# A change to a kernel

A Trainium2 kernel in Tile for eight cores. Each change is traced through the code before it is run; then its result is given, and at the end why.

## The inputs

From the reference program:

~~~python
kernel_name = 'mk_xattn_ffn_d1_seqx_r4_a1f975'
~~~

The reference program's inputs, by name, type and shape, before any split over the cores:

~~~text
x: bfloat16 [4, 512, 512]
ctx_1024: bfloat16 [4, 512, 256]
L0_xattn_Wq: bfloat16 [512, 512]
L0_xattn_bq: bfloat16 [512]
L0_xattn_Wk: bfloat16 [256, 512]
L0_xattn_bk: bfloat16 [512]
L0_xattn_Wv: bfloat16 [256, 512]
L0_xattn_bv: bfloat16 [512]
L0_xattn_Wkv_dca: bfloat16 [256, 1024]
L0_xattn_bkv_dca: bfloat16 [1024]
L0_xattn_qn_w: bfloat16 [32]
L0_xattn_qn_b: bfloat16 [32]
L0_xattn_kn_w: bfloat16 [32]
L0_xattn_kn_b: bfloat16 [32]
L0_xattn_kn_dca_w: bfloat16 [32]
L0_xattn_kn_dca_b: bfloat16 [32]
L0_xattn_Wo: bfloat16 [512, 512]
L0_xattn_bo: bfloat16 [512]
L0_ffn_gate_w: bfloat16 [64, 512]
L0_ffn_w_gate: bfloat16 [64, 352, 512]
L0_ffn_w_up: bfloat16 [64, 352, 512]
L0_ffn_w_down: bfloat16 [64, 512, 352]
L0_ffn_sh_gate: bfloat16 [704, 512]
L0_ffn_sh_up: bfloat16 [704, 512]
L0_ffn_sh_down: bfloat16 [512, 704]
~~~

## The kernel

This version passes the check below. Parts that the changes do not touch are left out, as marked.

~~~python
from contextlib import ExitStack
import concourse.bass as bass
from concourse import mybir
from concourse.masks import make_identity
BF = mybir.dt.bfloat16
F32 = mybir.dt.float32
I32 = mybir.dt.int32
ALU = mybir.AluOpType
ACTF = mybir.ActivationFunctionType
AX = mybir.AxisListType
RG = [list(range(8))]
CORES = ("core_a", "core_b", "hbm")
D, H, HD, NK, NDCA = 512, 16, 32, 496, 16
NE, F, CAP, FS = 8, 352, 384, 704
NT = 16
FT = [0, 128, F - 128]
# ... lines 17 to 26 left out
def kernel(tc, ins, outs):
    nc = tc.nc
    out = outs[0]
    V, S, G, PE = nc.vector, nc.scalar, nc.gpsimd, nc.tensor
    A = {k.replace("L0_xattn_", "").replace("L0_ffn_", ""): v for k, v in ins.items()}
    ydram = nc.dram_tensor("ydram", [2048 + CAP, D], BF, kind="Internal")
    xall = nc.dram_tensor("xall", [2048, D], BF, kind="Internal")
    with ExitStack() as es:
        cst = es.enter_context(tc.sbuf_pool(name="cst", bufs=1))
        wts = es.enter_context(tc.sbuf_pool(name="wts", bufs=1))
        ptr = es.enter_context(tc.psum_pool(name="ptr", bufs=2))
        S.preload_act_table_set("natural_log_exp_and_others")
        pid = V.partition_id()
        p1 = es.enter_context(ExitStack())
        at = p1.enter_context(tc.sbuf_pool(name="at", bufs=1))
        tmp = p1.enter_context(tc.sbuf_pool(name="tmp", bufs=2))
        brow = at.tile([1, 3072], BF, name="brow")
        def load_bias(eng, nm, o, n):
            eng.dma_start(out=brow[:, o:o + n], in_=A[nm][:].unsqueeze(0))
        cT = at.tile([128, 2, 512], BF, name="cT")
        nc.sync.dma_start_transpose(out=cT[:], in_=A["ctx_1024"][0, :, :])
        wkT = at.tile([128, 8, 256], BF, name="wkT")
        nc.sync.dma_start_transpose(out=wkT[:, 0:4, :], in_=A["Wk"][:, :])
        nc.sync.dma_start_transpose(out=wkT[:, 4:8, :], in_=A["Wv"][:, :])
        xb = at.tile([128, 2, D], BF, name="xb")
        nc.scalar.dma_start(out=xb[:], in_=A["x"][0, :, :].rearrange("(a p) d -> p a d", p=128))
        load_bias(nc.scalar, "bk", 512, 512)
        load_bias(nc.scalar, "bv", 1024, 512)
        wqT = at.tile([128, 4, 512], BF, name="wqT")
        nc.sync.dma_start_transpose(out=wqT[:], in_=A["Wq"][:, :])
        load_bias(nc.scalar, "bq", 0, 512)
        load_bias(nc.scalar, "bkv_dca", 1536, 1024)
        wkv = at.tile([128, 2, 2, D], BF, name="wkv")
        nc.sync.dma_start(out=wkv[:, :, 0, :], in_=A["Wk"][:, :].rearrange("(a p) d -> p a d", p=128))
        nc.sync.dma_start(out=wkv[:, :, 1, :], in_=A["Wv"][:, :].rearrange("(a p) d -> p a d", p=128))
        aff0 = at.tile([6, 32], BF, name="aff0")
        for i, nm in enumerate(("qn_w", "qn_b", "kn_w", "kn_b", "kn_dca_w", "kn_dca_b")):
            nc.gpsimd.dma_start(out=aff0[i:i + 1, :], in_=A[nm][:].unsqueeze(0))
        wdkT = at.tile([128, 4, 256], BF, name="wdkT")
        nc.sync.dma_start_transpose(out=wdkT[:], in_=A["Wkv_dca"][:, 0:512])
        wdc = at.tile([128, 2, 1024], BF, name="wdc")
        nc.sync.dma_start(out=wdc[:, :, 512:1024], in_=A["Wkv_dca"][:, 512:1024].rearrange("(a p) d -> p a d", p=128))
        ident = cst.tile([128, 128], BF, name="ident")
        make_identity(nc, ident[:])
        cmat = at.tile([128, 128], BF, name="cmat")
        G.memset(cmat[:], 0.0)
        for r in range(4):
            G.memset(cmat[32 * r:32 * r + 32, 32 * r:32 * r + 32], -1.0 / HD)
        G.affine_select(out=cmat[:], in_=cmat[:], compare_op=ALU.not_equal, fill=1.0 - 1.0 / HD, base=0, pattern=[[-1, 128]], channel_multiplier=1)
        selk = at.tile([128, 64], BF, name="selk")
        G.memset(selk[:], 0.0)
        G.tensor_copy(selk[0:32, 0:32], cmat[0:32, 0:32])
        G.tensor_copy(selk[64:96, 32:64], cmat[64:96, 64:96])
        ones = cst.tile([128, 128], BF, name="ones")
        V.memset(ones[:], 1.0)
        epsc = cst.tile([128, 2], F32, name="epsc")
        V.memset(epsc[:, 0:1], 1e-5)
        V.memset(epsc[:, 1:2], 1e-6)
        hmn = at.tile([128, 128], BF, name="hmn")
        V.memset(hmn[:], 0.0)
        for r in range(4):
            V.memset(hmn[32 * r:32 * r + 32, 32 * r:32 * r + 32], 1.0 / HD)
        qm = at.tile([128, 4, 4, 256], BF, name="qm")
        V.memset(qm[:], 0.0)
        selj = cst.tile([16, 8, 16], BF, name="selj")
        G.memset(selj[:], 1.0)
        G.affine_select(out=selj[:], in_=selj[:], compare_op=ALU.is_equal, fill=0.0, base=0, pattern=[[0, 8], [1, 16]], channel_multiplier=-1)
        bmask = cst.tile([128, 8, 32], BF, name="bmask")
        G.memset(bmask[:], 1.0)
        G.affine_select(out=bmask[:], in_=bmask[:], compare_op=ALU.is_ge, fill=0.0, base=0, pattern=[[-16, 8], [0, 32]], channel_multiplier=1)
        G.affine_select(out=bmask[:], in_=bmask[:], compare_op=ALU.is_ge, fill=0.0, base=15, pattern=[[16, 8], [0, 32]], channel_multiplier=-1)
        wgT = wts.tile([128, 4, NE * F], BF, name="wgT")
        wuT = wts.tile([128, 4, NE * F], BF, name="wuT")
        wdT = wts.tile([128, 3, NE, D], BF, name="wdT")
        shT = wts.tile([128, 2, 4, FS], BF, name="shT")
        sdT = wts.tile([128, 6, D], BF, name="sdT")
        def load_weights():
            for i, nm in enumerate(("sh_gate", "sh_up")):
                nc.sync.dma_start_transpose(out=shT[:, i, :, :], in_=A[nm][:, :])
            nc.sync.dma_start_transpose(out=sdT[:, 0:5, :], in_=A["sh_down"][:, 0:640])
            nc.sync.dma_start_transpose(out=sdT[:, 5:6, :], in_=A["sh_down"][:, FS - 128:FS])
            for h in range(2):
                for nm, dst in (("w_gate", wgT), ("w_up", wuT)):
                    n = NE * F // 2
                    src = A[nm][:, :, :].flatten_outer_dims()
                    nc.sync.dma_start_transpose(out=dst[:, :, h * n:(h + 1) * n], in_=src[h * n:(h + 1) * n, :])
                src = A["w_down"][:, :, :].flatten_outer_dims()[h * 2048:(h + 1) * 2048, :]
                dv = wdT[:].rearrange("p m e d -> p m (e d)")[:, :, h * 2048:(h + 1) * 2048]
                nc.sync.dma_start_transpose(out=dv[:, 0:2, :], in_=src[:, 0:256])
                nc.sync.dma_start_transpose(out=dv[:, 2:3, :], in_=src[:, F - 128:F])
            G.memset(wdT[0:32, 2, :, :], 0.0)
            G.memset(sdT[0:64, 5, :], 0.0)
        wo = at.tile([128, 4, D], BF, name="wo")
        nc.sync.dma_start(out=wo[:], in_=A["Wo"][:, :].rearrange("(a p) d -> p a d", p=128))
        load_bias(nc.sync, "bo", 2560, 512)
        gT = at.tile([128, 4, 64], BF, name="gT")
        nc.sync.dma_start_transpose(out=gT[:], in_=A["gate_w"][:, :])
        load_weights()
        zero = cst.tile([128, 1, D], BF, name="zero")
        G.memset(zero[:], 0.0)
        def row_norm(dst, src, eps, f32dst=None):
            st = tmp.tile([128, 2, 6], F32, name="st")
            mv = tmp.tile([128, 2, 2], F32, name="mv")
            for a in range(2):
                V.bn_stats(st[:, a, :], src[:, a, :])
                V.bn_aggr(mv[:, a, :], st[:, a, :])
            rs = tmp.tile([128, 2], F32, name="rs")
            ve = tmp.tile([128, 2], F32, name="ve")
            S.activation(ve[:], mv[:, :, 1], ACTF.Ln, bias=epsc[:, 0:1])
            S.activation(rs[:], ve[:], ACTF.Exp, scale=-0.5)
            for a in range(2):
                V.tensor_scalar(dst[:, a, :], src[:, a, :], mv[:, a, 0:1], rs[:, a:a + 1], ALU.subtract, ALU.mult)
        def transpose_rows(dst, src, k0=0):
            ps = ptr.tile([128, 4, 256], BF, name="tr")
            for a in range(2):
# ... lines 142 to 341 stand in the diff
        iot = cst.tile([128, 128], BF, name="iot")
        G.iota(iot[:], pattern=[[1, 128]], base=0, channel_multiplier=0, allow_small_or_imprecise_dtypes=True)
        pcol = cst.tile([128, 1], F32, name="pcol")
        G.iota(pcol[:], pattern=[[0, 1]], base=0, channel_multiplier=1, allow_small_or_imprecise_dtypes=True)
        tcon = cst.tile([128, NT, NE, 3], BF, name="tcon")
        G.iota(tcon[:].rearrange("p t e j -> p t (e j)"), pattern=[[1, NT], [0, NE * 3]], base=1, channel_multiplier=0, allow_small_or_imprecise_dtypes=True)
        jcon = cst.tile([128, 1, 3], F32, name="jcon")
        G.iota(jcon[:, 0, :], pattern=[[1, 3]], base=0, channel_multiplier=0, allow_small_or_imprecise_dtypes=True)
        dumo = cst.tile([128, 3], F32, name="dumo")
# ... lines 351 to 356 stand in the diff
                for kt in range(4):
                    np_ = 128 if kt < 3 else NK - 384
                    PE.matmul(po[a][:, h % 8, :], ptl[:np_, kt, a * 128:(a + 1) * 128], vsb[:np_, kt, h, :], start=(kt == 0), stop=(kt == 3))
        def finish(po, hh):
            for a in range(2):
                rz = tmp.tile([128, 8], F32, name="rz")
                V.reciprocal(rz[:], po[a][:, :, HD])
                cm = tmp.tile([128, 8, HD], F32, name="cm")
                V.tensor_tensor(cm[:], po[a][:, :, 0:HD], rz[:].unsqueeze(2).to_broadcast([128, 8, HD]), ALU.mult)
                V.tensor_tensor(ctx[:, a, hh * 256:(hh + 1) * 256], cm[:].rearrange("p h d -> p (h d)"), cxd[:, a, hh * 256:(hh + 1) * 256], ALU.add)
        prev = None
        po = None
        for h in range(H):
            ps = pb.tile([128, 4, 256], F32, name="big")
            for kt in range(4):
                PE.matmul(ps[:, kt, :], kT[:, h // 4, kt * 128:(kt + 1) * 128], qm[:, h // 4, h % 4, :], start=True, stop=True)
            ptl = tmp.tile([128, 4, 256], BF, name="ptl")
            S.activation(ptl[:], ps[:], ACTF.Exp)
            next(side, None)
            if prev is not None:
                if prev[1] % 8 == 0:
                    po = [pb.tile([128, 8, HD + 1], F32, name="sm") for _ in range(2)]
                pv_head(po, *prev)
                if prev[1] % 8 == 7:
                    finish(po, prev[1] // 8)
            prev = (ptl, h)
        for _ in side:
            pass
        px = []
        for a in range(2):
            p_ = ptr.tile([128, 512], F32, name="tr")
            PE.matmul(p_[:], ident[:], xb[:, a, :], start=True, stop=False, skip_group_check=True)
            PE.matmul(p_[:], ones[0:1, :], brow[:, 2560:3072], start=False, stop=False, skip_group_check=True)
# ... lines 390 to 395 stand in the diff
            with tc.For_i(0, H) as h:
                qh = qf[:, bass.ds(h, 1), :].rearrange("p o t -> p (o t)")
                kb = kT[:, bass.ds(h // 4, 1), :].rearrange("p o t -> p (o t)")
                nm = tmp.tile([128, 2], BF, name="mx")
                ps = pb.tile([128, 2, 512], F32, name="big")
                for a in range(2):
                    PE.matmul(ps[:, a, 0:NK], qh[:, a * 128:(a + 1) * 128], kb[:, 0:NK], start=True, stop=True)
                V.tensor_reduce(nm[:], ps[:, :, 0:NK], AX.X, ALU.max, negate=True)
                pst = pb.tile([1, 256], BF, name="big")
                for a in range(2):
                    PE.transpose(pst[:, a * 128:(a + 1) * 128], nm[:, a:a + 1], ident[:])
                nmT = tmp.tile([1, 256], BF, name="nmT")
                V.tensor_copy(nmT[:], pst[:])
                ps = pb.tile([128, 4, 256], F32, name="big")
                for kt in range(4):
                    PE.matmul(ps[:, kt, :], kb[:, kt * 128:(kt + 1) * 128], qh, start=True, stop=False)
                    PE.matmul(ps[:, kt, :], ones[0:1, :], nmT[:], start=False, stop=True)
                ptl = tmp.tile([128, 4, 256], BF, name="ptl")
                S.activation(ptl[:], ps[:], ACTF.Exp)
                pn = pb.tile([128, 2, HD + 1], F32, name="sm")
                for a in range(2):
                    for kt in range(4):
                        np_ = 128 if kt < 3 else NK - 384
                        PE.matmul(pn[:, a, :], ptl[:np_, kt, a * 128:(a + 1) * 128], vsb[:np_, kt, bass.ds(h, 1), :].rearrange("p o t -> p (o t)"), start=(kt == 0), stop=(kt == 3))
                rz = tmp.tile([128, 2], F32, name="rz2")
                V.reciprocal(rz[:], pn[:, :, HD])
                for a in range(2):
                    V.scalar_tensor_tensor(ctx[:, a, bass.ds(h * HD, HD)], pn[:, a, 0:HD], rz[:, a:a + 1], cxd[:, a, bass.ds(h * HD, HD)], ALU.mult, ALU.add)
        order = es.enter_context(ExitStack())
        order.enter_context(tc.manual_schedule(engines={mybir.EngineType.PE, mybir.EngineType.DVE, mybir.EngineType.Activation}))
        cxT = at.tile([128, 4, 256], BF, name="xaT")
        x1 = wts.tile([128, 2, D], F32, name="x1")
        xn = at.tile([128, 2, D], F32, name="wdc")
        xh = wts.tile([128, 2, D], BF, name="xh")
        xl = at.tile([128, 2, D], BF, name="xl")
        xhT = wts.tile([128, 4, 256], BF, name="xhT")
        xlT = at.tile([128, 4, 256], BF, name="xa")
        w2 = wts.tile([128, 2, 64], BF, name="w2")
        st = tmp.tile([128, 2, 6], F32, name="st")
        mv = tmp.tile([128, 2, 2], F32, name="mv")
        rs = tmp.tile([128, 2], F32, name="rs")
        nb = tmp.tile([128, 2], F32, name="nb")
        pts = []
        for a in range(2):
            pst = pb.tile([128, 4, 128], BF, name="big")
            for k in range(4):
                PE.transpose(pst[:, k, :], ctx[:, a, k * 128:(k + 1) * 128], ident[:])
            pts.append(pst)
        V.tensor_copy(cxT[:, :, 0:128], pts[0][:])
        S.copy(cxT[:, :, 128:256], pts[1][:])
        for a in range(2):
            aa = slice(a * 128, (a + 1) * 128)
            for k in range(4):
                PE.matmul(px[a][:], cxT[:, k, aa], wo[:, k, :], start=False, stop=(k == 3), skip_group_check=True)
        for a in range(2):
            V.bn_stats(st[:, a, :], px[a][:])
            V.bn_aggr(mv[:, a, :], st[:, a, :])
            S.activation(rs[:, a:a + 1], mv[:, a, 1:2], ACTF.Ln, bias=epsc[:, 0:1])
            S.activation(rs[:, a:a + 1], rs[:, a:a + 1], ACTF.Exp, scale=-0.5)
        for a in range(2):
            V.scalar_tensor_tensor(nb[:, a:a + 1], mv[:, a, 0:1], -1.0, rs[:, a:a + 1], ALU.mult, ALU.mult)
            V.tensor_scalar(xh[:, a, :], px[a][:], mv[:, a, 0:1], rs[:, a:a + 1], ALU.subtract, ALU.mult)
            S.activation(xn[:, a, :], px[a][:], ACTF.Identity, bias=nb[:, a:a + 1], scale=rs[:, a:a + 1])
        wall = wts.tile([128, 8, 2, 64], BF, name="wall")
        with tc.collective(replica_groups=RG, shared_outs=[xall[:], wall[:]], sems=2) as cc:
            rx, rw = cc.sems
            cc.remote_dma_broadcast_einops(xall[:].rearrange("(r a p) d -> r p a d", p=128, a=2), xh[:], remote_sem=rx, repeat="R p a d -> S R p a d")
            pl = pb.tile([128, 2, 64], F32, name="sm")
            for a in range(2):
                V.tensor_tensor(xl[:, a, :], xn[:, a, :], xh[:, a, :], ALU.subtract)
            pts = []
            for a in range(2):
                pst = pb.tile([128, 2, 4, 128], BF, name="big")
                for i, src in enumerate((xh, xl)):
                    for k in range(4):
                        PE.transpose(pst[:, i, k, :], src[:, a, k * 128:(k + 1) * 128], ident[:])
                pts.append(pst)
            for a in range(2):
                aa = slice(a * 128, (a + 1) * 128)
                V.tensor_copy(xhT[:, :, aa], pts[a][:, 0])
                S.copy(xlT[:, :, aa], pts[a][:, 1])
            for a in range(2):
                aa = slice(a * 128, (a + 1) * 128)
                for i, t in enumerate((xhT, xlT)):
# ... lines 480 to 482 left out
            for f in range(2):
                pg = pb.tile([128, 2, 512], F32, name="big")
# ... lines 485 to 488 left out
            m8 = tmp.tile([128, 2, 8], F32, name="m8")
            nmx = tmp.tile([128, 2], F32, name="nmx")
            e = tmp.tile([128, 2, 64], F32, name="e")
            zz = tmp.tile([128, 2], F32, name="zz")
            em = tmp.tile([128, 2, 64], F32, name="em")
            s6 = tmp.tile([128, 2], F32, name="s6")
            for a in range(2):
                V.max(m8[:, a, :], pl[:, a, :])
                V.tensor_scalar_mul(nmx[:, a:a + 1], m8[:, a, 0:1], -1.0)
                S.activation(e[:, a, :], pl[:, a, :], ACTF.Exp, bias=nmx[:, a:a + 1], accum_out=zz[:, a:a + 1])
            V.tensor_scalar_max(e[:], e[:], 1e-30)
            for a in range(2):
                V.scalar_tensor_tensor(em[:, a, :], pl[:, a, :], m8[:, a, 5:6], e[:, a, :], ALU.is_ge, ALU.mult, accum_out=s6[:, a:a + 1])
            dn = tmp.tile([128, 2], F32, name="dn")
            V.scalar_tensor_tensor(dn[:], zz[:], 1e-20, s6[:], ALU.mult, ALU.add)
            rn = tmp.tile([128, 2], F32, name="rn")
            V.reciprocal(rn[:], dn[:])
            V.tensor_tensor(w2[:], em[:], rn[:].unsqueeze(2).to_broadcast([128, 2, 64]), ALU.mult)
            cc.remote_dma_broadcast_einops(wall[:], w2[:], remote_sem=rw, repeat="R p a f -> S p R a f")
            for a in range(2):
                S.copy(x1[:, a, :], px[a][:])
            for f in range(2):
                sg = wts.tile([128, 256], BF, name=f"esg{f}")
                S.activation(sg[:], early[f][:, 0, :256], ACTF.Silu)
# ... lines 513 to 519 left out
        V.tensor_scalar(mk[:], wc[:], 0.0, None, ALU.is_gt)
        zer2 = wts.tile([128, 1, D], BF, name="zer2")
        V.memset(zer2[:], 0.0)
        nc.sync.dma_start(out=ydram[:].rearrange("(a p) d -> p a d", p=128), in_=zer2[:].to_broadcast([128, 19, D]))
        for f in range(2):
            V.tensor_tensor(hs[:, f, :], early[f][0][:, :256], early[f][1][:], ALU.mult)
        p1.close()
        ls = es.enter_context(tc.sbuf_pool(name="ls", bufs=1, reuse_waits="tile"))
        lt = es.enter_context(tc.sbuf_pool(name="lt", bufs=2, reuse_waits="tile"))
        lg_ = es.enter_context(tc.sbuf_pool(name="lg_", bufs=4, reuse_waits="tile"))
        pgu = es.enter_context(tc.psum_pool(name="pgu", bufs=1, reuse_waits="tile"))
# ... lines 531 to 540 left out
        for i in range(2):
            V.memset(gts[i][:, 256:], 0.0)
            V.memset(uts[i][:, 256:], 0.0)
            G.memset(hts[i][:], 0.0)
# ... lines 545 to 548 left out
        base = ls.tile([128, 2, D], F32, name="base")
        smul = {}
        def shared_gate_up(f):
# ... lines 552 to 558 left out
            S.activation(sg[:, :256], pg[:, :256], ACTF.Silu)
            smul[f] = (pu, sg)
        def shared_mul(f):
            pu, sg = smul[f]
            V.tensor_tensor(hs[:, f, :], pu[:, :256], sg[:, :256], ALU.mult)
        def shared_down(a):
# ... lines 565 to 567 left out
            V.tensor_tensor(base[:, a, :], po_[:], x1[:, a, :], ALU.add)
# ... lines 569 to 571 left out
        def one_hot(e, mm=True):
            if e not in ohd:
                oh = lt.tile([128, NT, 64, 2], BF, name="oh")
                V.tensor_tensor(oh[:], iot[:].rearrange("p (s b) -> p s b", b=2).unsqueeze(1).to_broadcast([128, NT, 64, 2]),
                                pmd[:, :, e, :].unsqueeze(2).to_broadcast([128, NT, 64, 2]), ALU.is_equal)
# ... lines 577 to 603 left out
        pp = ptr.tile([128, NT, NE], F32, name="tr")
# ... lines 605 to 642 left out
        pc = ptr.tile([1, NE], F32, name="tr")
# ... lines 644 to 660 left out
            ps = ptr.tile([128, 4, 256], BF, name="tr")
# ... lines 662 to 665 left out
            ps = ptr.tile([128, 4, 128], BF, name="tr")
# ... lines 667 to 677 left out
        def gate_up(e, m):
# ... lines 679 to 681 left out
            c0 = e * F + FT[m]
# ... lines 683 to 737 left out
        for i in range(14):
            pw = ptr.tile([128, 512], F32, name="tr")
# ... lines 740 to 747 left out
        with tc.collective(replica_groups=RG, shared_outs=[y8[:], fall[:]], sems=8) as cc:
            sem = cc.sems
            for i, (a, c) in enumerate(pieces):
                cc.remote_dma_broadcast_einops(y8[:, a, :, c], yv[a][:, :, c], remote_sem=sem[i], rearrange="R S p d -> S p R d")
            for i, (a, c) in enumerate(pieces):
# ... lines 753 to 757 left out
                cc.remote_dma_broadcast_einops(fall[:, a, :, c], fin[:, a, c], remote_sem=sem[4 + i], repeat="R p d -> S p R d")
# ... lines 759 to 763 left out
~~~

## The check

Each version is built for the chip and then run in the instruction-level simulator with its race detector on. The run must end, and the outputs must be finite and agree with the reference within bounds. A version can fail by a data race, a semaphore race, a deadlock, NaN or inf, wrong values, a read of memory that it has not written, or a refusal by the build. The simulator fills memory that was never written with NaN and refuses most reads of bytes that still belong to an earlier tile. Tile gives a tile its slot at its first write; tiles of one tag take their slots in the order in which the code first writes them, while other ready work may be reordered; a deadlock over slots is found when the kernel is built.

## Change 1, to the kernel above

~~~diff
--- before.py
+++ after.py
@@ -142,200 +142,6 @@
                 for k in range(4):
                     PE.transpose(ps[:, k, a * 128:(a + 1) * 128], src[:, a, k * 128:(k + 1) * 128], ident[:])
             V.tensor_copy(dst[:], ps[:])
-        pk_ctx = es.enter_context(ExitStack())
-        pk = pk_ctx.enter_context(tc.psum_pool(name="pk", bufs=3))
-        def evac(i, dst, src):
-            if i % 2:
-                V.tensor_copy(dst, src)
-            else:
-                S.copy(dst, src)
-        wkv5 = wkv[:].rearrange("p a f (h t d) -> p a (f h) t d", t=2, d=HD)
-        bkv5 = brow[:, 512:1536].rearrange("o (h t d) -> o h t d", t=2, d=HD)
-        wkc = at.tile([128, 2, H, HD], BF, name="wkc")
-        for k in range(2):
-            ps = pk.tile([128, 512], F32, name="pr")
-            for i in range(8):
-                PE.matmul(ps[:, i * 64:(i + 1) * 64], wkT[:, i, k * 128:(k + 1) * 128], selk[:], start=True, stop=True)
-            evac(k, wkc[:, k, :, :].rearrange("p h d -> p (h d)"), ps[:])
-        bcol = at.tile([128, 12], BF, name="bcol")
-        def bias_cols(c0, rows):
-            ps = ptr.tile([128, 4], F32, name="tr")
-            for i, r in enumerate(rows):
-                PE.matmul(ps[:, i:i + 1], r, ones[0:1, 0:1], start=True, stop=True)
-            V.tensor_copy(bcol[:, c0:c0 + 4], ps[:])
-        bkk = at.tile([1, H, HD], BF, name="bkk")
-        V.tensor_copy(bkk[:], bkv5[:, :, 0, :])
-        bias_cols(0, [bkk[:, 4 * b:4 * b + 4, :] for b in range(4)])
-        xa = at.tile([128, 2, D], BF, name="xa")
-        row_norm(xa, xb, 1e-5)
-        xaT = at.tile([128, 4, 256], BF, name="xaT")
-        transpose_rows(xaT, xa)
-        wqc = at.tile([128, 4, D], BF, name="wq")
-        for k in range(4):
-            ps = pk.tile([128, 512], F32, name="pr" if k % 2 else "va")
-            for b in range(4):
-                PE.matmul(ps[:, b * 128:(b + 1) * 128], wqT[:, b, k * 128:(k + 1) * 128], cmat[:], start=True, stop=True)
-            evac(k, wqc[:, k, :], ps[:])
-        bias_cols(4, [brow[:, b * 128:(b + 1) * 128] for b in range(4)])
-        aff4 = at.tile([6, 4, 32], BF, name="aff4")
-        V.tensor_copy(aff4[:], aff0[:].unsqueeze(1).to_broadcast([6, 4, 32]))
-        psa = ptr.tile([128, 6], BF, name="tr")
-        PE.transpose(psa[:], aff4[:].rearrange("p a b -> p (a b)"), ident[:6, :6])
-        aff = at.tile([128, 6], F32, name="aff")
-        V.tensor_copy(aff[:], psa[:])
-        sc = float(HD) ** -0.5
-        V.tensor_scalar_mul(aff[:, 0:2], aff[:, 0:2], sc)
-        vsb = at.tile([128, 4, H, HD + 1], BF, name="vsb")
-        G.memset(vsb[:, :, :, HD:HD + 1], 1.0)
-        kT = at.tile([128, 4, 512], BF, name="kT")
-        G.memset(kT[:, :, NK:512], 0.0)
-        def head_norm(dst, ps, pv, n, ac):
-            sq = tmp.tile([128, 512], BF, name="hsq")
-            S.square(sq[:, :n], ps)
-            PE.matmul(pv, hmn[:], sq[:, :n], start=True, stop=True)
-            rs = tmp.tile([128, 512], F32, name="hrs")
-            S.activation(rs[:, :n], pv, ACTF.Ln, bias=epsc[:, 1:2])
-            S.activation(rs[:, :n], rs[:, :n], ACTF.Exp, scale=-0.5)
-            kn = tmp.tile([128, 512], BF, name="hkn")
-            V.scalar_tensor_tensor(kn[:, :n], ps, aff[:, ac:ac + 1], rs[:, :n], ALU.mult, ALU.mult)
-            return kn
-        qT = at.tile([128, 4, 256], BF, name="qT")
-        def k_block(b):
-            ps = pk.tile([128, 512], F32, name="pr")
-            pv = pk.tile([128, 512], F32, name="va")
-            for k in range(2):
-                PE.matmul(ps[:], wkc[:, k, 4 * b:4 * b + 4, :], cT[:, k, :], start=(k == 0), stop=False)
-            PE.matmul(ps[:], cmat[:], bcol[:, b:b + 1].to_broadcast([128, 512]), start=False, stop=True)
-            kn = head_norm(None, ps[:], pv[:], 512, 2)
-            V.tensor_scalar(kT[:, b, 0:NK], kn[:, 0:NK], aff[:, 3:4], None, ALU.add)
-        def q_block(b2):
-            ps = pk.tile([128, 512], F32, name="pr")
-            pv = pk.tile([128, 512], F32, name="va")
-            for j in range(2):
-                b = b2 * 2 + j
-                o = ps[:, j * 256:(j + 1) * 256]
-                for k in range(4):
-                    PE.matmul(o, wqc[:, k, b * 128:(b + 1) * 128], xaT[:, k, :], start=(k == 0), stop=False)
-                PE.matmul(o, cmat[:], bcol[:, 4 + b:5 + b].to_broadcast([128, 256]), start=False, stop=True)
-            qn = head_norm(None, ps[:], pv[:], 512, 0)
-            for r in range(4):
-                rr = slice(32 * r, 32 * r + 32)
-                V.tensor_scalar(qm[rr, 2 * b2:2 * b2 + 2, r, :], qn[rr, :].rearrange("p (b t) -> p b t", b=2), aff[rr, 1:2], None, ALU.add)
-            G.tensor_scalar(qT[:, 2 * b2:2 * b2 + 2, :], qn[:].rearrange("p (b t) -> p b t", b=2), aff[:, 1:2], None, ALU.add)
-        for i in (0, 4, 1, 2, 5, 3):
-            k_block(i) if i < 4 else q_block(i - 4)
-        for kt in range(4):
-            np_ = 128 if kt < 3 else NK - 384
-            ps = pk.tile([128, 512], F32, name="pr")
-            for k in range(2):
-                PE.matmul(ps[:np_, :], cT[:, k, kt * 128:kt * 128 + np_], wkv5[:, k, :, 1, :], start=(k == 0), stop=False)
-            PE.matmul(ps[:np_, :], ones[0:1, :np_], bkv5[:, :, 1, :], start=False, stop=True)
-            if kt % 2:
-                V.tensor_copy(vsb[:np_, kt, :, 0:HD], ps[:np_, :].rearrange("p (h d) -> p h d", d=HD))
-            else:
-                S.copy(vsb[:np_, kt, :, 0:HD], ps[:np_, :].rearrange("p (h d) -> p h d", d=HD))
-        pk_ctx.close()
-        pb = p1.enter_context(tc.psum_pool(name="pb", bufs=2, reuse_waits="tile"))
-        flag = at.tile([1, 1], I32, name="flag")
-        cxd = at.tile([128, 2, 512], F32, name="cxd")
-        def side_work():
-            for k in range(2):
-                psw = ptr.tile([128, 512], F32, name="tr")
-                for b in range(4):
-                    PE.matmul(psw[:, b * 128:(b + 1) * 128], wdkT[:, b, k * 128:(k + 1) * 128], cmat[:], start=True, stop=True)
-                V.tensor_copy(wdc[:, k, 0:512], psw[:])
-            wdcc = wdc
-            bias_cols(8, [brow[:, 1536 + b * 128:1536 + (b + 1) * 128] for b in range(4)])
-            yield
-            psd = ptr.tile([128, 2, 64], F32, name="tr")
-            for b in range(4):
-                for k in range(2):
-                    PE.matmul(psd[:, 0, b * 16:(b + 1) * 16], wdcc[:, k, b * 128:(b + 1) * 128], cT[:, k, NK:512], start=(k == 0), stop=False)
-                PE.matmul(psd[:, 0, b * 16:(b + 1) * 16], cmat[:], bcol[:, 8 + b:9 + b].to_broadcast([128, 16]), start=False, stop=True)
-            psv0 = ptr.tile([16, 512], F32, name="tr")
-            for k in range(2):
-                PE.matmul(psv0[:], cT[:, k, NK:512], wdc[:, k, 512:1024], start=(k == 0), stop=False)
-            PE.matmul(psv0[:], ones[0:1, :16], brow[:, 2048:2560], start=False, stop=True)
-            vd = at.tile([16, 512], BF, name="vd")
-            V.tensor_copy(vd[:], psv0[:])
-            sqd = tmp.tile([128, 64], BF, name="sqd")
-            S.square(sqd[:], psd[:, 0, :64])
-            yield
-            PE.matmul(psd[:, 1, :64], hmn[:], sqd[:], start=True, stop=True)
-            rsd = tmp.tile([128, 64], F32, name="rsd")
-            S.activation(rsd[:], psd[:, 1, :64], ACTF.Ln, bias=epsc[:, 1:2])
-            S.activation(rsd[:], rsd[:], ACTF.Exp, scale=-0.5)
-            kdn = tmp.tile([128, 64], BF, name="kdn")
-            V.scalar_tensor_tensor(kdn[:], psd[:, 0, :64], aff[:, 4:5], rsd[:], ALU.mult, ALU.mult)
-            bdk = at.tile([128, 4, 4, 16], BF, name="bdk")
-            G.memset(bdk[:], 0.0)
-            for r in range(4):
-                V.tensor_scalar(bdk[32 * r:32 * r + 32, :, r, :], kdn[32 * r:32 * r + 32, :64].rearrange("p (b j) -> p b j", j=16), aff[32 * r:32 * r + 32, 5:6], None, ALU.add)
-            bdv = at.tile([128, 2, 8, HD], BF, name="bdv")
-            psv = ptr.tile([128, 2, 256], F32, name="tr")
-            for hf in range(2):
-                PE.matmul(psv[:, hf, :], selj[:].rearrange("j h k -> j (h k)"), vd[:, hf * 256:(hf + 1) * 256], start=True, stop=True)
-            for hf in range(2):
-                V.tensor_tensor(bdv[:, hf, :, :], psv[:, hf, :].rearrange("p (h d) -> p h d", d=HD), bmask[:], ALU.mult)
-            yield
-            pss = ptr.tile([128, 2, 256], F32, name="tr")
-            for a in range(2):
-                for b in range(4):
-                    for r in range(4):
-                        PE.matmul(pss[:, a, b * 64 + r * 16:b * 64 + (r + 1) * 16], qm[:, b, r, a * 128:(a + 1) * 128], bdk[:, b, r, :], start=True, stop=True)
-            sd3 = pss[:].rearrange("p a (h j) -> p (a h) j", j=16)
-            yield
-            md = tmp.tile([128, 32], F32, name="md")
-            V.reduce_max(md[:], sd3, AX.X)
-            sd = tmp.tile([128, 32, 16], F32, name="hrs")
-            V.tensor_tensor(sd[:], sd3, md[:].unsqueeze(2).to_broadcast([128, 32, 16]), ALU.subtract)
-            ed = tmp.tile([128, 32, 16], F32, name="hrs")
-            S.activation(ed[:], sd[:], ACTF.Exp)
-            zd = tmp.tile([128, 32], F32, name="zd")
-            V.reduce_sum(zd[:], ed[:], AX.X)
-            rd = tmp.tile([128, 32], F32, name="rd")
-            V.reciprocal(rd[:], zd[:])
-            pd = tmp.tile([128, 32, 16], BF, name="hkn")
-            V.tensor_tensor(pd[:], ed[:], rd[:].unsqueeze(2).to_broadcast([128, 32, 16]), ALU.mult)
-            yield
-            pst = ptr.tile([128, 4, 128], BF, name="tr")
-            pdT = at.tile([128, 4, 128], BF, name="pdT")
-            for g in range(4):
-                PE.transpose(pst[:, g, :], pd[:, g * 8:(g + 1) * 8, :], ident[:])
-            V.tensor_copy(pdT[:], pst[:])
-            yield
-            for a in range(2):
-                psx = ptr.tile([128, 512], F32, name="tr")
-                for hf in range(2):
-                    PE.matmul(psx[:, hf * 256:(hf + 1) * 256], pdT[:, a * 2 + hf, :], bdv[:, hf, :, :], start=True, stop=True)
-                V.tensor_copy(cxd[:, a, :], psx[:])
-            yield
-            sqk = at.tile([128, 4, 512], BF, name="wq")
-            sqq = at.tile([128, 4, 256], BF, name="xl")
-            G.tensor_tensor(sqq[:], qT[:], qT[:], ALU.mult)
-            G.tensor_tensor(sqk[:], kT[:], kT[:], ALU.mult)
-            yield
-            pn = ptr.tile([128, 96], F32, name="tr")
-            hs4 = hmn[:].rearrange("p (r d) -> p r d", d=HD)[:, :, 0]
-            for b in range(4):
-                for a in range(2):
-                    PE.matmul(pn[:, (a * 4 + b) * 4:(a * 4 + b) * 4 + 4], sqq[:, b, a * 128:(a + 1) * 128], hs4, start=True, stop=True)
-                for kt in range(4):
-                    PE.matmul(pn[:, 32 + (kt * 4 + b) * 4:36 + (kt * 4 + b) * 4], sqk[:, b, kt * 128:(kt + 1) * 128], hs4, start=True, stop=True)
-            yield
-            mx = tmp.tile([128, 2], BF, name="mx")
-            V.reduce_max(mx[:, 0:1], pn[:, 0:32], AX.X)
-            V.reduce_max(mx[:, 1:2], pn[:, 32:96], AX.X)
-            yield
-            pmx = ptr.tile([1, 2, 128], BF, name="tr")
-            for i in range(2):
-                PE.transpose(pmx[:, i, :], mx[:, i:i + 1], ident[:])
-            yield
-            m2 = tmp.tile([1, 2], F32, name="m2")
-            V.reduce_max(m2[:], pmx[:], AX.X)
-            V.tensor_scalar(flag[:], m2[:, 0:1], m2[:, 1:2], 70.0 * 70.0 / 1024.0, ALU.mult, ALU.is_gt)
-            yield
-        side = side_work()
         utri = cst.tile([128, 128], BF, name="utri")
         G.memset(utri[:], 1.0)
         G.affine_select(out=utri[:], in_=utri[:], compare_op=ALU.is_gt, fill=0.0, base=0, pattern=[[1, 128]], channel_multiplier=-1)
@@ -351,6 +157,242 @@
         G.iota(dumo[:], pattern=[[128, 3]], base=DUMMY + 128, channel_multiplier=1, allow_small_or_imprecise_dtypes=True)
         pidt = cst.tile([1, 1], BF, name="pidt")
         V.tensor_copy(pidt[:], iot[0:1, bass.ds(pid * 8, 1)])
+        pk_ctx = es.enter_context(ExitStack())
+        pk = pk_ctx.enter_context(tc.psum_pool(name="pk", bufs=3))
+        order1 = es.enter_context(ExitStack())
+        order1.enter_context(tc.manual_schedule(engines={mybir.EngineType.PE, mybir.EngineType.DVE, mybir.EngineType.Activation}))
+        for i in range(12):
+            pw = ptr.tile([128, 512], F32, name="tr")
+            PE.matmul(pw[:], ones[:], ones[:].unsqueeze(1).to_broadcast([128, 4, 128]), start=True, stop=True)
+        wkv5 = wkv[:].rearrange("p a f (h t d) -> p a (f h) t d", t=2, d=HD)
+        bkv5 = brow[:, 512:1536].rearrange("o (h t d) -> o h t d", t=2, d=HD)
+        wkc = at.tile([128, 2, H, HD], BF, name="wkc")
+        wqc = at.tile([128, 4, D], BF, name="wq")
+        bcol = at.tile([128, 12], BF, name="bcol")
+        def evac(i, dst, src):
+            if i % 2:
+                V.tensor_copy(dst, src)
+            else:
+                S.copy(dst, src)
+        def bias_cols(c0, rows):
+            ps = ptr.tile([128, 4], F32, name="tr")
+            for i, r in enumerate(rows):
+                PE.matmul(ps[:, i:i + 1], r, ones[0:1, 0:1], start=True, stop=True)
+            return ps
+        bkk = at.tile([1, H, HD], BF, name="bkk")
+        V.tensor_copy(bkk[:], bkv5[:, :, 0, :])
+        aff4 = at.tile([6, 4, 32], BF, name="aff4")
+        V.tensor_copy(aff4[:], aff0[:].unsqueeze(1).to_broadcast([6, 4, 32]))
+        pbk = bias_cols(0, [bkk[:, 4 * b:4 * b + 4, :] for b in range(4)])
+        xa = at.tile([128, 2, D], BF, name="xa")
+        xst = tmp.tile([128, 2, 6], F32, name="st")
+        xmv = tmp.tile([128, 2, 2], F32, name="mv")
+        for a in range(2):
+            V.bn_stats(xst[:, a, :], xb[:, a, :])
+            V.bn_aggr(xmv[:, a, :], xst[:, a, :])
+        xve = tmp.tile([128, 2], F32, name="ve")
+        xrs = tmp.tile([128, 2], F32, name="rs")
+        S.activation(xve[:], xmv[:, :, 1], ACTF.Ln, bias=epsc[:, 0:1])
+        S.activation(xrs[:], xve[:], ACTF.Exp, scale=-0.5)
+        V.tensor_copy(bcol[:, 0:4], pbk[:])
+        psa = ptr.tile([128, 6], BF, name="tr")
+        PE.transpose(psa[:], aff4[:].rearrange("p a b -> p (a b)"), ident[:6, :6])
+        aff = at.tile([128, 6], F32, name="aff")
+        V.tensor_copy(aff[:], psa[:])
+        sc = float(HD) ** -0.5
+        V.tensor_scalar_mul(aff[:, 0:2], aff[:, 0:2], sc)
+        for k in range(2):
+            ps = pk.tile([128, 512], F32, name="pr")
+            for i in range(8):
+                PE.matmul(ps[:, i * 64:(i + 1) * 64], wkT[:, i, k * 128:(k + 1) * 128], selk[:], start=True, stop=True)
+            evac(k, wkc[:, k, :, :].rearrange("p h d -> p (h d)"), ps[:])
+        for a in range(2):
+            V.tensor_scalar(xa[:, a, :], xb[:, a, :], xmv[:, a, 0:1], xrs[:, a:a + 1], ALU.subtract, ALU.mult)
+        vsb = at.tile([128, 4, H, HD + 1], BF, name="vsb")
+        G.memset(vsb[:, :, :, HD:HD + 1], 1.0)
+        kT = at.tile([128, 4, 512], BF, name="kT")
+        G.memset(kT[:, :, NK:512], 0.0)
+        xaT = at.tile([128, 4, 256], BF, name="xaT")
+        blk = {}
+        def blk_a(i, pool, names):
+            ps = pool.tile([128, 512], F32, name=names[0])
+            if i < 4:
+                for k in range(2):
+                    PE.matmul(ps[:], wkc[:, k, 4 * i:4 * i + 4, :], cT[:, k, :], start=(k == 0), stop=False)
+                PE.matmul(ps[:], cmat[:], bcol[:, i:i + 1].to_broadcast([128, 512]), start=False, stop=True)
+            else:
+                for j in range(2):
+                    b = (i - 4) * 2 + j
+                    o = ps[:, j * 256:(j + 1) * 256]
+                    for k in range(4):
+                        PE.matmul(o, wqc[:, k, b * 128:(b + 1) * 128], xaT[:, k, :], start=(k == 0), stop=False)
+                    PE.matmul(o, cmat[:], bcol[:, 4 + b:5 + b].to_broadcast([128, 256]), start=False, stop=True)
+            sq = tmp.tile([128, 512], BF, name="hsq")
+            S.square(sq[:], ps[:])
+            blk[i] = (ps, sq)
+        def blk_b(i, pool, names):
+            ps, sq = blk[i]
+            pv = pool.tile([128, 512], F32, name=names[1])
+            PE.matmul(pv[:], hmn[:], sq[:], start=True, stop=True)
+            rs = tmp.tile([128, 512], F32, name="hrs")
+            S.activation(rs[:], pv[:], ACTF.Ln, bias=epsc[:, 1:2])
+            S.activation(rs[:], rs[:], ACTF.Exp, scale=-0.5)
+            blk[i] = (ps, rs)
+        def blk_c(i):
+            ps, rs = blk[i]
+            ac = 2 if i < 4 else 0
+            kn = tmp.tile([128, 512], BF, name="hkn")
+            V.scalar_tensor_tensor(kn[:], ps[:], aff[:, ac:ac + 1], rs[:], ALU.mult, ALU.mult)
+            if i < 4:
+                V.tensor_scalar(kT[:, i, 0:NK], kn[:, 0:NK], aff[:, 3:4], None, ALU.add)
+            else:
+                b2 = i - 4
+                for r in range(4):
+                    rr = slice(32 * r, 32 * r + 32)
+                    V.tensor_scalar(qm[rr, 2 * b2:2 * b2 + 2, r, :], kn[rr, :].rearrange("p (b t) -> p b t", b=2), aff[rr, 1:2], None, ALU.add)
+        def v_block(kt):
+            np_ = 128 if kt < 3 else NK - 384
+            ps = pk.tile([128, 512], F32, name="pr")
+            for k in range(2):
+                PE.matmul(ps[:np_, :], cT[:, k, kt * 128:kt * 128 + np_], wkv5[:, k, :, 1, :], start=(k == 0), stop=False)
+            PE.matmul(ps[:np_, :], ones[0:1, :np_], bkv5[:, :, 1, :], start=False, stop=True)
+            evac(kt, vsb[:np_, kt, :, 0:HD], ps[:np_, :].rearrange("p (h d) -> p h d", d=HD))
+        PRVA = ("pr", "va")
+        blk_a(0, pk, PRVA)
+        psx = ptr.tile([128, 4, 256], BF, name="tr")
+        for a in range(2):
+            for k in range(4):
+                PE.transpose(psx[:, k, a * 128:(a + 1) * 128], xa[:, a, k * 128:(k + 1) * 128], ident[:])
+        V.tensor_copy(xaT[:], psx[:])
+        pbk = bias_cols(4, [brow[:, b * 128:(b + 1) * 128] for b in range(4)])
+        for k in range(4):
+            ps = pk.tile([128, 512], F32, name="pr" if k % 2 else "va")
+            for b in range(4):
+                PE.matmul(ps[:, b * 128:(b + 1) * 128], wqT[:, b, k * 128:(k + 1) * 128], cmat[:], start=True, stop=True)
+            evac(k, wqc[:, k, :], ps[:])
+            if k == 0:
+                V.tensor_copy(bcol[:, 4:8], pbk[:])
+        blk_b(0, pk, PRVA)
+        blk_a(4, pk, PRVA)
+        blk_c(0)
+        blk_a(1, pk, PRVA)
+        blk_b(4, pk, PRVA)
+        blk_c(4)
+        v_block(0)
+        blk_b(1, pk, PRVA)
+        v_block(1)
+        blk_c(1)
+        v_block(2)
+        v_block(3)
+        pk_ctx.close()
+        pb = p1.enter_context(tc.psum_pool(name="pb", bufs=2, reuse_waits="tile"))
+        flag = at.tile([1, 1], I32, name="flag")
+        cxd = at.tile([128, 2, 512], F32, name="cxd")
+        def side_work():
+            TR = ("tr", "tr")
+            for i in (2, 5, 3):
+                blk_a(i, ptr, TR)
+                yield
+                blk_b(i, ptr, TR)
+                blk_c(i)
+                yield
+            for k in range(2):
+                psw = ptr.tile([128, 512], F32, name="tr")
+                for b in range(4):
+                    PE.matmul(psw[:, b * 128:(b + 1) * 128], wdkT[:, b, k * 128:(k + 1) * 128], cmat[:], start=True, stop=True)
+                V.tensor_copy(wdc[:, k, 0:512], psw[:])
+            pbk = bias_cols(8, [brow[:, 1536 + b * 128:1536 + (b + 1) * 128] for b in range(4)])
+            V.tensor_copy(bcol[:, 8:12], pbk[:])
+            sqk = at.tile([128, 4, 512], BF, name="wq")
+            sqq = at.tile([128, 4, 256], BF, name="xl")
+            for r in range(4):
+                rr = slice(32 * r, 32 * r + 32)
+                G.tensor_tensor(sqq[rr], qm[rr, :, r, :], qm[rr, :, r, :], ALU.mult)
+            yield
+            psd = ptr.tile([128, 2, 64], F32, name="tr")
+            for b in range(4):
+                for k in range(2):
+                    PE.matmul(psd[:, 0, b * 16:(b + 1) * 16], wdc[:, k, b * 128:(b + 1) * 128], cT[:, k, NK:512], start=(k == 0), stop=False)
+                PE.matmul(psd[:, 0, b * 16:(b + 1) * 16], cmat[:], bcol[:, 8 + b:9 + b].to_broadcast([128, 16]), start=False, stop=True)
+            psv0 = ptr.tile([16, 512], F32, name="tr")
+            for k in range(2):
+                PE.matmul(psv0[:], cT[:, k, NK:512], wdc[:, k, 512:1024], start=(k == 0), stop=False)
+            PE.matmul(psv0[:], ones[0:1, :16], brow[:, 2048:2560], start=False, stop=True)
+            sqd = tmp.tile([128, 64], BF, name="sqd")
+            S.square(sqd[:], psd[:, 0, :])
+            vd = at.tile([16, 512], BF, name="vd")
+            V.tensor_copy(vd[:], psv0[:])
+            V.tensor_tensor(sqk[:, 0:2, :], kT[:, 0:2, :], kT[:, 0:2, :], ALU.mult)
+            yield
+            PE.matmul(psd[:, 1, :], hmn[:], sqd[:], start=True, stop=True)
+            rsd = tmp.tile([128, 64], F32, name="rsd")
+            S.activation(rsd[:], psd[:, 1, :], ACTF.Ln, bias=epsc[:, 1:2])
+            S.activation(rsd[:], rsd[:], ACTF.Exp, scale=-0.5)
+            kdn = tmp.tile([128, 64], BF, name="kdn")
+            V.scalar_tensor_tensor(kdn[:], psd[:, 0, :], aff[:, 4:5], rsd[:], ALU.mult, ALU.mult)
+            bdk = at.tile([128, 4, 4, 16], BF, name="bdk")
+            G.memset(bdk[:], 0.0)
+            for r in range(4):
+                V.tensor_scalar(bdk[32 * r:32 * r + 32, :, r, :], kdn[32 * r:32 * r + 32, :64].rearrange("p (b j) -> p b j", j=16), aff[32 * r:32 * r + 32, 5:6], None, ALU.add)
+            yield
+            bdv = at.tile([128, 2, 8, HD], BF, name="bdv")
+            psv = ptr.tile([128, 2, 256], F32, name="tr")
+            for hf in range(2):
+                PE.matmul(psv[:, hf, :], selj[:].rearrange("j h k -> j (h k)"), vd[:, hf * 256:(hf + 1) * 256], start=True, stop=True)
+            pss = ptr.tile([128, 2, 256], F32, name="tr")
+            for a in range(2):
+                for b in range(4):
+                    for r in range(4):
+                        PE.matmul(pss[:, a, b * 64 + r * 16:b * 64 + (r + 1) * 16], qm[:, b, r, a * 128:(a + 1) * 128], bdk[:, b, r, :], start=True, stop=True)
+            sd3 = pss[:].rearrange("p a (h j) -> p (a h) j", j=16)
+            for hf in range(2):
+                V.tensor_tensor(bdv[:, hf, :, :], psv[:, hf, :].rearrange("p (h d) -> p h d", d=HD), bmask[:], ALU.mult)
+            md = tmp.tile([128, 32], F32, name="md")
+            V.reduce_max(md[:], sd3, AX.X)
+            sd = tmp.tile([128, 32, 16], F32, name="hrs")
+            V.tensor_tensor(sd[:], sd3, md[:].unsqueeze(2).to_broadcast([128, 32, 16]), ALU.subtract)
+            yield
+            ed = tmp.tile([128, 32, 16], F32, name="hrs")
+            S.activation(ed[:], sd[:], ACTF.Exp)
+            zd = tmp.tile([128, 32], F32, name="zd")
+            V.reduce_sum(zd[:], ed[:], AX.X)
+            rd = tmp.tile([128, 32], F32, name="rd")
+            V.reciprocal(rd[:], zd[:])
+            pd = tmp.tile([128, 32, 16], BF, name="hkn")
+            V.tensor_tensor(pd[:], ed[:], rd[:].unsqueeze(2).to_broadcast([128, 32, 16]), ALU.mult)
+            V.tensor_tensor(sqk[:, 2:4, :], kT[:, 2:4, :], kT[:, 2:4, :], ALU.mult)
+            yield
+            yield
+            pn = ptr.tile([128, 96], F32, name="tr")
+            hs4 = hmn[:].rearrange("p (r d) -> p r d", d=HD)[:, :, 0]
+            for b in range(4):
+                for a in range(2):
+                    PE.matmul(pn[:, (a * 4 + b) * 4:(a * 4 + b) * 4 + 4], sqq[:, b, a * 128:(a + 1) * 128], hs4, start=True, stop=True)
+                for kt in range(4):
+                    PE.matmul(pn[:, 32 + (kt * 4 + b) * 4:36 + (kt * 4 + b) * 4], sqk[:, b, kt * 128:(kt + 1) * 128], hs4, start=True, stop=True)
+            pst = ptr.tile([128, 4, 128], BF, name="tr")
+            pdT = at.tile([128, 4, 128], BF, name="pdT")
+            for g in range(4):
+                PE.transpose(pst[:, g, :], pd[:, g * 8:(g + 1) * 8, :], ident[:])
+            mx = tmp.tile([128, 2], BF, name="mx")
+            V.reduce_max(mx[:, 0:1], pn[:, 0:32], AX.X)
+            V.reduce_max(mx[:, 1:2], pn[:, 32:96], AX.X)
+            V.tensor_copy(pdT[:], pst[:])
+            yield
+            pmx = ptr.tile([1, 2, 128], BF, name="tr")
+            for i in range(2):
+                PE.transpose(pmx[:, i, :], mx[:, i:i + 1], ident[:])
+            m2 = tmp.tile([1, 2], F32, name="m2")
+            V.reduce_max(m2[:], pmx[:], AX.X)
+            V.tensor_scalar(flag[:], m2[:, 0:1], m2[:, 1:2], 70.0 * 70.0 / 1024.0, ALU.mult, ALU.is_gt)
+            yield
+            for a in range(2):
+                psx = ptr.tile([128, 512], F32, name="tr")
+                for hf in range(2):
+                    PE.matmul(psx[:, hf * 256:(hf + 1) * 256], pdT[:, a * 2 + hf, :], bdv[:, hf, :, :], start=True, stop=True)
+                V.tensor_copy(cxd[:, a, :], psx[:])
+            yield
+        side = side_work()
         ctx = at.tile([128, 2, D], BF, name="wkc")
         def pv_head(po, ptl, h):
             for a in range(2):
@@ -390,6 +432,7 @@
             px.append(p_)
         pv_head(po, *prev)
         finish(po, 1)
+        order1.close()
         unsafe = nc.values_load(flag[0:1, 0:1], min_val=0, max_val=1)
         with tc.If(unsafe != 0):
             qf = qm[:].rearrange("p b r t -> p (b r) t")
~~~

### Trace

1. The diff, hunk by hunk.
 - Hunk 1 deletes the first attention section: `evac`, `bias_cols`, `head_norm`, `k_block`, `q_block`, the V loop, `pb`, `flag`, `cxd`, the old `side_work`, and the tile `qT`.
 - Hunk 2, after `pidt`, re-adds this section under `order1`, a manual schedule for PE, DVE and Activation.
 - Hunk 2 also adds 12 warm-up matmuls in tag `tr`, splits each block into `blk_a`, `blk_b` and `blk_c`, and moves blocks 2, 5 and 3 into `side_work` with `tr` tiles.
 - Hunk 2 squares `qm` slices on GpSimd in place of `qT`, and writes `cxd` in the last stage of the generator.
 - Hunk 3 adds `order1.close()` before `values_load`.
 - Unchanged between hunks 2 and 3: `finish`, the head loop, and `px`.

2. PSUM space. `pk` has tags `pr` and `va` with 3 buffers of one bank each, so 6 banks, and `ptr` has 2, so 8 in all. After `pk_ctx.close()`, `big` is 4 KiB per partition (2 banks) times 2, `sm` is 2 banks and `tr` is 2, again 8. The Trainium skill's PSUM page gives 8 banks of 2 KiB per partition, so both phases fit.

3. Can the 12 warm-ups exhaust `tr`? `pw` is written by one matmul and has no reader, so each slot is released by its own writer. The operands `ones` are memset earlier. No other engine is involved.

4. Slots of `tr` before the heads. In order: `pbk` for columns 0:4, `psa`, `psx`, `pbk` for columns 4:8. The first is read by `V.tensor_copy(bcol[:, 0:4], pbk[:])` ahead of `psx`. `psa` is read into `aff` ahead of the fourth. Every needed read precedes the next claim in code order, which is also the order held on PE and DVE.

5. Does `blk_a(4, pk, PRVA)`, placed before `blk_c(0)`, wait in a circle? The `pr` tiles are wkc0, wkc1, ps0, k=1, k=3, ps4. Four of the five earlier ones are evacuated by then. Even if ps4 had to take ps0's slot, it would wait on `blk_c(0)` on DVE, which needs only `blk_b(0)`'s Exp, and that comes from an earlier matmul. Nothing there depends on ps4, so no cycle exists.
 - `hsq`, `hrs` and `hkn` have two buffers. sq0 is read in `blk_b(0)` before sq1 is written; rs0 is read in `blk_c(0)` before rs4 is written.

6. Stages of `side_work`, counted by `yield`. The loop `for i in (2, 5, 3)` has two per trip.
 - Calls 1 to 6: a2; b2 and c2; a5; b5 and c5; a3; b3 and c3.
 - Call 7: `psw`, `bcol[:, 8:12]`, `sqq`. Call 8: `psd`, `psv0`, `vd`. Call 9: `kdn`, `bdk`. Call 10: `bdv`, `pss`, `sd`. Call 11: `ed`, `pd`. Call 12: empty, from the doubled `yield`.
 - Call 13: `pn`, `pdT`. Call 14: `pmx`, `flag`. Call 15: `V.tensor_copy(cxd[:, a, :], psx[:])`.
 Head h makes call h+1 by `next(side, None)`.

7. Are `kT` and `qm` ready for each head? Head 0 reads block 0 of each; `blk_c(0)` and `blk_c(4)` ran before the loop. Head 4 reads `kT[:, 1]` and `qm[:, 1]`, also ready. Head 8 reads `kT[:, 2]`, written in call 2 (h=1), and `qm[:, 2]`, written in call 4 (h=3). Head 12 reads `kT[:, 3]`, from call 6 (h=5). All precede their use.

8. Is `cxd` ready for `finish`? It reads `cxd[:, a, hh * 256:(hh + 1) * 256]` as the second input of its last `V.tensor_tensor`. Trips by hand:
 - h=0: call 1, `prev` is None.
 - h=1: call 2, then `pv_head` for head 0.
 - h=8: call 9 (`kdn`, `bdk`), then `prev[1]` is 7, so `if prev[1] % 8 == 7` holds and `finish(po, 0)` is issued. It reads `cxd[:, 0, 0:256]` and `cxd[:, 1, 0:256]`.
 - h=14: call 15 performs the first write of `cxd`.
 - h=15: call 16 ends the generator; `finish(po, 1)` follows the loop.
 The read at h=8 therefore comes six heads before the first write.

9. Could anything else fill `cxd` first? Its only lines are the `at.tile` call, the copies of call 15, and the reads in `finish` and in the `tc.If` branch. No memset exists. In the deleted generator the `cxd` stage was the seventh, run at h=6, ahead of h=8; three block pairs and other stages now push it to the fifteenth. DVE is held to code order, so the schedule cannot lift the copy over the read. A dependency derived from code order would make the later copy wait for the earlier read, not the reverse. The copy's sources also come later: `pdT` is produced in call 13.

10. Remaining `tr` slots in the generator. psw0, psw1 and `pbk` are each read before a third claim. `psv` takes `psv0`'s slot after `vd`; `pss` takes `psd`'s after `kdn`; `pn` and `pst` follow the reads of `psv` and `pss`; `pmx` follows the `mx` reads; the two `psx` follow `pdT` and `m2`. This ordering shows no cycle.

11. Other new operands. `G.tensor_tensor(sqq[rr], ...)` stays in SBUF, legal for GpSimd, which the Trainium skill's PSUM page bars from PSUM only. Its quarters 32r to 32r+31 of `qm[:, :, r, :]` hold exactly what `qT` held, for all four blocks, written by calls up to 4. `sqk` reuses tag `wq` of `wqc`, whose last read is `blk_a(5)` in call 3. No printed user of `qT` remains. `flag` is written in call 14, before `values_load`.

12. Weighing. The read of `cxd` in `finish(po, 0)` at h=8 is certain on every schedule and touches bytes no instruction has written; the heads' slots and operands otherwise hold up. Its result would be NaN in `ctx` for heads 0 to 7, but the unwritten read itself is met first. The forecast is a failure by a read of never-written memory.

Verdict before the run: it reads memory that it has not written, or goes out of bounds (chance of passing: 3 in 100).

### Result

The version read memory that it had not written, or went out of bounds.

~~~text
concourse.bass_interp.WorkerFailure: Worker process crashed during simulation: 1 (exit code 1), 2 (exit code 1), 3 (exit code 1), 4 (exit code 1), 5 (exit code 1), 6 (exit code 1), 7 (exit code 1), 8 (exit code 1)
Worker 1 raised RuntimeError: Attempt to read data for sbuf tensor cxd_421 (id: 63) accessed memory that's uninitialized
(The other workers' errors are in this exception's `raised`, and on stderr.)
~~~

## Trying a fix

Steps 8 and 9 found this fault. Worker 1 names `cxd_421`, the tile that `finish(po, 0)` reads at h=8. A repair must bring generator call 15 ahead of that read; advancing `side` twice per head does so at h=7 and leaves `finish` unchanged.

~~~diff
--- before.py
+++ after.py
@@ -415,4 +415,5 @@
             ptl = tmp.tile([128, 4, 256], BF, name="ptl")
             S.activation(ptl[:], ps[:], ACTF.Exp)
+            next(side, None)
             next(side, None)
             if prev is not None:
~~~

Head h now makes calls 2h+1 and 2h+2, so both `cxd` copies stand at h=7, before `finish(po, 0)`. Blocks 2, 5 and 3 only arrive earlier, and `wkc` is last read at h=2, before `ctx` takes its slot. The order among `tr` tiles and the space totals do not change, so no new slot cycle is expected. The main risk is a second fault in code that the aborted run never reached. Chance of passing: 88 in 100.

The patched version passed the check.

The pass confirms that the fifteenth call, now at h=7, precedes `finish(po, 0)`; the patched version was not run on a chip. The patch cures the fault: the add in `finish(po, 0)` now stands after the copies and depends on them, which is the dependency that was missing. It gives up the spread of one stage per head: `side` is spent at h=7, so heads 8 to 15 have no stage beside them. Moving call 15 is not the only repair: `finish` could instead hold its product and add `cxd` after call 15.

## Why change 1 failed

The deciding rule is that dependencies follow written order, with or without the manual schedule: a read written ahead of the write gets no dependency on it. The rule comes from how Tile orders accesses. Before the change, the `cxd` stage's place as seventh call protected `finish`. A chip would be harmed too (not run): the add would take leftover SBUF bytes into `ctx` for heads 0 to 7, and on the ordinary path no later line rewrites them.

The trace in hindsight. Steps 8 and 9 decided it, with step 6's count beneath them, and all three hold. The block loop gives 6 yields and the stages after it 9, which makes the 15. The 8-bank sum, the readiness of `kT` and `qm` and the `tr` order also recount correctly.

The pass of the patched version settles for the checker the doubts closed in steps 5, 10 and 11, the slot orders and the `sqq` operands, since those lines stand in it unchanged; only the heads beside which the stages run differ. The trace named no second fault.

To carry over. When work is spread over a generator advanced once per loop trip and stages are added or moved, recount the call that first writes each buffer and compare it with the trip of its first reader. No schedule, manual or Tile's own, will repair a read written ahead of its producer.
